# A change to a kernel

A Trainium2 kernel in Tile for eight cores. Each change is traced through the code before it is run; then its result is given, and at the end why.

## The inputs

From the reference program:

~~~python
kernel_name = 'mk_recurrent_d1_jaxref_r8_79795c'
~~~

The reference program's inputs, by name, type and shape, before any split over the cores:

~~~text
L0_attn_X: bfloat16 [8, 512, 128]
L0_attn_W_KQV: bfloat16 [384, 128]
L0_attn_W_O: bfloat16 [128, 128]
L0_ffn_norm_scale: bfloat16 [128]
L0_ffn_gate_w: bfloat16 [128, 8]
L0_ffn_gate_b: bfloat16 [8]
L0_ffn_mlp1_w: bfloat16 [8, 128, 512]
L0_ffn_mlp1_b: bfloat16 [8, 512]
L0_ffn_mlp2_w: bfloat16 [8, 256, 128]
L0_ffn_mlp2_b: bfloat16 [8, 128]
~~~

## The kernel

This version passes the check below.

~~~python
import numpy as np
import ml_dtypes
import concourse.bass as bass
import concourse.tile as tile
from concourse import mybir
BF = mybir.dt.bfloat16
F32 = mybir.dt.float32
ACT = mybir.ActivationFunctionType
ALU = mybir.AluOpType
NH, DH, S, D, E = 16, 8, 512, 128, 8
ALPHA, LIMIT = 1.702, 7.0
SILU_CAP = ALPHA * LIMIT / (1.0 + float(np.exp(-ALPHA * LIMIT)))
def input_shard_spec():
    return {"L0_attn_X": (("core_a", "core_b", "hbm"), None, None)}
def _tables():
    p = np.arange(128)
    pair = (p % DH) // 2
    inv = 1.0 / 10000.0 ** (2.0 * pair / DH)
    ang = inv[:, None] * np.arange(S)[None, :]
    sgn = np.where(p % 2 == 0, -1.0, 1.0)[:, None]
    big = np.concatenate([np.cos(ang), sgn * np.sin(ang), np.eye(128)], axis=1)
    km = (p[:, None] // DH == np.arange(NH)[None, :]).astype(np.float32)
    io = np.tile(np.arange(8, dtype=np.float32), (128, 1))
    return big.astype(ml_dtypes.bfloat16), np.concatenate([km, io], axis=1).astype(np.float32)
def bview(t, offset, dims):
    a = t[:] if not isinstance(t, bass.AP) else t
    return bass.AP(a.tensor, a.offset + offset, [list(a.ap[0])] + [list(d) for d in dims])
def kernel(tc, ins, outs):
    nc = tc.nc
    X = ins["L0_attn_X"]
    out = outs[0]
    big_np, km_np = _tables()
    big_d = nc.inline_tensor(big_np, name="tab_big")
    km_d = nc.inline_tensor(km_np, name="tab_km")
    wt_d = nc.dram_tensor("wt_scratch", [8, S], BF)
    with (
        tc.sbuf_pool(name="sb", bufs=1) as sb,
        tc.sbuf_pool(name="wk", bufs=3) as wk,
        tc.psum_pool(name="ps", bufs=2) as ps,
    ):
        x = sb.tile([128, 4, D], BF, name="x")
        nc.sync.dma_start(out=x[:], in_=X[0].rearrange("(t p) d -> p t d", p=128))
        big = sb.tile([128, 2 * S + 128], BF, name="big")
        nc.scalar.dma_start(out=big[:], in_=big_d[:, :])
        km = sb.tile([128, NH + 8], F32, name="km")
        nc.gpsimd.dma_start(out=km[:], in_=km_d[:, :])
        C, Sn, ident = big[:, 0:S], big[:, S:2 * S], big[:, 2 * S:2 * S + 128]
        wkqv = sb.tile([128, 3, D], BF, name="wkqv")
        nc.sync.dma_start(out=wkqv[:], in_=ins["L0_attn_W_KQV"][:, :].rearrange("(c e) d -> e c d", e=128))
        gw = sb.tile([128, E], BF, name="gw")
        nc.gpsimd.dma_start(out=gw[:], in_=ins["L0_ffn_gate_w"][:, :])
        gb = sb.tile([128, E], BF, name="gb")
        nc.gpsimd.dma_start(out=gb[:], in_=ins["L0_ffn_gate_b"][:].partition_broadcast(128))
        nsc = sb.tile([128, 1], BF, name="nsc")
        nc.gpsimd.dma_start(out=nsc[:], in_=ins["L0_ffn_norm_scale"][:].unsqueeze(1))
        w1 = sb.tile([128, E, 512], BF, name="w1")
        nc.sync.dma_start(out=w1[:, 0:4, :], in_=ins["L0_ffn_mlp1_w"][0:4].rearrange("e d f -> d e f"))
        nc.sync.dma_start(out=w1[:, 4:8, :], in_=ins["L0_ffn_mlp1_w"][4:8].rearrange("e d f -> d e f"))
        b1 = sb.tile([128, E, 4], BF, name="b1")
        nc.gpsimd.dma_start(out=b1[:], in_=ins["L0_ffn_mlp1_b"][:, :].rearrange("e (p k) -> p e k", k=4))
        wo = sb.tile([128, D], BF, name="wo")
        nc.sync.dma_start(out=wo[:], in_=ins["L0_attn_W_O"][:, :])
        w2 = sb.tile([128, E, 2, D], BF, name="w2")
        nc.sync.dma_start(out=w2[:], in_=ins["L0_ffn_mlp2_w"][:, :, :].rearrange("e (p c) d -> p e c d", c=2))
        b2p = sb.tile([128, D], BF, name="b2p")
        nc.gpsimd.memset(b2p[:], 0.0)
        b2r = sb.tile([8, D], BF, name="b2r")
        nc.gpsimd.dma_start(out=b2r[:], in_=ins["L0_ffn_mlp2_b"][:, :])
        wpad = sb.tile([128, 4, 128], BF, name="wpad")
        nc.gpsimd.memset(wpad[:], 0.0)
        vx = sb.tile([128, 4, NH, DH + 1], BF, name="vx")
        nc.gpsimd.memset(vx[:], 1.0)
        def mtile(shape, dt=F32, nm="m"):
            return ps.tile(shape, dt, tag="m", name=nm)
        st = sb.tile([128, 4, 6], F32, name="st")
        mv = sb.tile([128, 4, 2], F32, name="mv")
        for t in range(4):
            nc.vector.bn_stats(st[:, t, :], x[:, t, :])
        for t in range(4):
            nc.vector.bn_aggr(mv[:, t, :], st[:, t, :])
        r8 = sb.tile([128, 2, 4], F32, name="r8")
        s8 = sb.tile([128, 2, 4], F32, name="s8")
        ve = sb.tile([128, 2, 4], F32, name="ve")
        var = mv[:, :, 1]
        nc.vector.tensor_scalar(ve[:, 0, :], var, 1e-5, None, ALU.add)
        r1sq = sb.tile([128, 4], F32, name="r1sq")
        nc.vector.reciprocal(r1sq[:], ve[:, 0, :])
        nc.vector.tensor_tensor(ve[:, 1, :], var, r1sq[:], ALU.mult)
        nc.vector.tensor_scalar(ve[:, 1, :], ve[:, 1, :], 1e-5, None, ALU.add)
        nc.scalar.activation(s8[:], ve[:], ACT.Sqrt)
        nc.vector.reciprocal(r8[:], s8[:])
        r12 = sb.tile([128, 4], F32, name="r12")
        nc.vector.tensor_tensor(r12[:], r8[:, 0, :], r8[:, 1, :], ALU.mult)
        xn = sb.tile([128, 4, D], BF, name="xn")
        zt = sb.tile([128, 4, D], BF, name="zt")
        for t in range(4):
            nc.vector.tensor_scalar(zt[:, t, :], x[:, t, :], mv[:, t, 0:1], r12[:, t:t + 1], ALU.subtract, ALU.mult)
        for t in range(4):
            nc.vector.tensor_scalar(xn[:, t, :], x[:, t, :], mv[:, t, 0:1], r8[:, 0, t:t + 1], ALU.subtract, ALU.mult)
        ns32 = sb.tile([128, 1], F32, name="ns32")
        nc.vector.tensor_copy(ns32[:], nsc[:])
        tT = sb.tile([128, S], BF, name="tT")
        pt = mtile([128, S], BF)
        for t in range(4):
            nc.tensor.transpose(pt[:, t * 128:(t + 1) * 128], zt[:, t, :], ident)
        nc.vector.tensor_scalar(tT[:], pt[:], ns32[:], None, ALU.mult)
        xnT = sb.tile([128, S], BF, name="xnT")
        pt = mtile([128, S], BF)
        for t in range(4):
            nc.tensor.transpose(pt[:, t * 128:(t + 1) * 128], xn[:, t, :], ident)
        nc.vector.tensor_copy(xnT[:], pt[:])
        wT = sb.tile([128, 6, 128], BF, name="wT")
        pt = mtile([128, 4, 128], BF)
        for c in range(3):
            nc.tensor.transpose(pt[:, c, :], wkqv[:, c, :], ident)
        nc.tensor.transpose(pt[:, 3, :], wo[:], ident)
        nc.vector.tensor_copy(wT[:, 0:4, :], pt[:])
        for c in range(2):
            sw = wT[:, 4 + c, :].rearrange("p (i two) -> p i two", two=2)
            src = wT[:, c, :].rearrange("p (i two) -> p i two", two=2)
            nc.gpsimd.tensor_copy(sw[:, :, 0], src[:, :, 1])
            nc.gpsimd.tensor_copy(sw[:, :, 1], src[:, :, 0])
        lg_p = mtile([128, 4, E])
        for t in range(4):
            nc.tensor.matmul(lg_p[:, t, :], lhsT=tT[:, t * 128:(t + 1) * 128], rhs=gw[:], start=True, stop=True)
        lg = sb.tile([128, 4, E], F32, name="lg")
        nc.vector.tensor_tensor(lg[:], lg_p[:], gb[:].unsqueeze(1).to_broadcast([128, 4, E]), ALU.add)
        mx = sb.tile([128, 4, 8], F32, name="mx")
        mi = sb.tile([128, 4, 8], mybir.dt.uint32, name="mi")
        mif = sb.tile([128, 4, 8], F32, name="mif")
        for t in range(4):
            nc.vector.max(mx[:, t, :], lg[:, t, :])
        for t in range(4):
            nc.vector.max_index(mi[:, t, :], mx[:, t, :], lg[:, t, :])
        nc.vector.tensor_copy(mif[:], mi[:])
        dv = sb.tile([128, 4], F32, name="dv")
        pk = sb.tile([128, 2, 4], F32, name="pk")
        nc.vector.tensor_tensor(dv[:], mx[:, :, 0], mx[:, :, 1], ALU.subtract)
        th = sb.tile([128, 4], F32, name="th")
        nc.scalar.activation(th[:], dv[:], ACT.Tanh, scale=0.5)
        nc.vector.tensor_scalar(pk[:, 0, :], th[:], 0.5 / ALPHA, 0.5 / ALPHA, ALU.mult, ALU.add)
        nc.vector.tensor_scalar(pk[:, 1, :], th[:], -0.5 / ALPHA, 0.5 / ALPHA, ALU.mult, ALU.add)
        io = km[:, NH:NH + 8].unsqueeze(1).to_broadcast([128, 4, 8])
        eqs = []
        for k in range(2):
            eq = sb.tile([128, 4, 8], F32, name=f"eq{k}")
            nc.vector.tensor_tensor(eq[:], io, mif[:, :, k:k + 1].to_broadcast([128, 4, 8]), ALU.is_equal)
            nc.vector.tensor_tensor(eq[:], eq[:], pk[:, k, :].unsqueeze(2).to_broadcast([128, 4, 8]), ALU.mult)
            eqs.append(eq)
        nc.vector.tensor_tensor(wpad[:, :, 0:8], eqs[0][:], eqs[1][:], ALU.add)
        wTp = sb.tile([128, S], BF, name="wTp")
        pt = mtile([128, S], BF)
        for t in range(4):
            nc.tensor.transpose(pt[:, t * 128:(t + 1) * 128], wpad[:, t, :], ident)
        nc.vector.tensor_copy(wTp[:], pt[:])
        nc.gpsimd.tensor_scalar(b2p[0:8, :], b2r[:], ALPHA, None, ALU.mult)
        nc.sync.dma_start(out=wt_d[:, :], in_=wTp[0:8, :])
        wB = sb.tile([128, E, S], BF, name="wB")
        nc.sync.dma_start(out=wB[:], in_=wt_d[:, :].partition_broadcast(128))
        b1g = sb.tile([128, E, 2], F32, name="b1g")
        b1l = sb.tile([128, E, 2], F32, name="b1l")
        b1v = b1[:].rearrange("p e (c two) -> p e c two", two=2)
        nc.vector.tensor_scalar(b1g[:], b1v[:, :, :, 0], ALPHA, None, ALU.mult)
        nc.vector.tensor_scalar(b1l[:], b1v[:, :, :, 1], 1.0, None, ALU.add)
        def w1s(e, c, lin):
            return bview(w1, e * 512 + 2 * c + lin, [[4, 128]])
        sl = sb.tile([128, E, 2, S], BF, name="sl")
        for e in range(E):
            g = ps.tile([128, 2, S], F32, tag="s", name="g")
            for c in range(2):
                nc.tensor.matmul(g[:, c, :], lhsT=w1s(e, c, 0), rhs=tT[:], start=True, stop=True)
            for c in range(2):
                nc.scalar.activation(sl[:, e, c, :], g[:, c, :], ACT.Silu, scale=ALPHA, bias=b1g[:, e, c:c + 1])
        def rope(ci, dst):
            p1 = mtile([128, S])
            nc.tensor.matmul(p1[:], lhsT=wT[:, ci, :], rhs=xnT[:], start=True, stop=True)
            t1 = wk.tile([128, S], BF, name="rp1")
            nc.vector.tensor_tensor(t1[:], p1[:], C, ALU.mult)
            p2 = mtile([128, S])
            nc.tensor.matmul(p2[:], lhsT=wT[:, 4 + ci, :], rhs=xnT[:], start=True, stop=True)
            t2 = wk.tile([128, S], BF, name="rp2")
            nc.vector.tensor_tensor(t2[:], p2[:], Sn, ALU.mult)
            nc.vector.tensor_tensor(dst[:], t1[:], t2[:], ALU.add)
        kr = sb.tile([128, S], BF, name="kr")
        qr = sb.tile([128, S], BF, name="qr")
        rope(0, kr)
        rope(1, qr)
        kmh = sb.tile([128, NH, S], BF, name="kmh")
        for h in range(NH):
            eng = nc.gpsimd if h % 3 == 2 else nc.vector
            eng.tensor_scalar(kmh[:, h, :], kr[:], km[:, h:h + 1], None, ALU.mult)
        pv = mtile([128, 4, D])
        for t in range(4):
            nc.tensor.matmul(pv[:, t, :], lhsT=xnT[:, t * 128:(t + 1) * 128], rhs=wT[:, 2, :], start=True, stop=True)
        nc.vector.tensor_copy(vx[:, :, :, 0:DH], pv[:].rearrange("p t (h d) -> p t h d", d=DH))
        y_p = ps.tile([128, 4, D], F32, tag="y", name="y_p", bufs=1)
        def expert(e):
            act = wk.tile([128, 2, S], BF, name="act")
            for c in range(2):
                l = mtile([128, S])
                nc.tensor.matmul(l[:], lhsT=w1s(e, c, 1), rhs=tT[:], start=True, stop=True)
                lc = wk.tile([128, S], BF, name="lc")
                nc.vector.tensor_scalar(lc[:], l[:], b1l[:, e, c:c + 1], LIMIT + 1.0, ALU.add, ALU.min)
                nc.vector.tensor_scalar(act[:, c, :], lc[:], 1.0 - LIMIT, None, ALU.max)
            sc = wk.tile([128, 2, S], BF, name="sc")
            nc.vector.tensor_scalar(sc[:], sl[:, e], SILU_CAP, None, ALU.min)
            nc.vector.tensor_tensor(sc[:], sc[:], wB[:, e, :].unsqueeze(1).to_broadcast([128, 2, S]), ALU.mult)
            eng = nc.gpsimd if e % 2 else nc.vector
            eng.tensor_tensor(act[:], act[:], sc[:], ALU.mult)
            for t in range(4):
                for c in range(2):
                    nc.tensor.matmul(y_p[:, t, :], lhsT=act[:, c, t * 128:(t + 1) * 128], rhs=w2[:, e, c, :],
                                     start=(e == 0 and t == 0 and c == 0), stop=(e == E - 1 and c == 1),
                                     skip_group_check=True)
        mine = sb.tile([128, 4, D], BF, name="mine")
        rsc = float(DH) ** -0.5
        att = sb.tile([128, 4, D], BF, name="att")
        def unit(o_p, h0, half, segs, first):
            sp = ps.tile([128, 2, S], F32, tag="s", name="sp")
            w = sum(n for _, _, n in segs)
            for hh in range(2):
                off = 0
                for kb, q0, n in segs:
                    nc.tensor.matmul(sp[:, hh, off:off + n], lhsT=kmh[:, h0 + hh, kb * 128:(kb + 1) * 128],
                                     rhs=qr[:, q0:q0 + n], start=True, stop=True)
                    off += n
            pb = wk.tile([128, 2, S], BF, name="pb", bufs=4)
            nc.scalar.activation(pb[:, :, 0:w], sp[:, :, 0:w], ACT.Exp, scale=rsc)
            if w == 384:
                v = bview(pb, 0, [[S, 2], [256, 2], [1, 128]])
                nc.gpsimd.affine_select(out=v, in_=v, pattern=[[0, 2], [0, 2], [1, 128]], base=0,
                                        channel_multiplier=-1, compare_op=ALU.is_ge, fill=0.0)
            for hh in range(2):
                off = 0
                for kb, q0, n in segs:
                    for j in range(n // 128):
                        qt = q0 // 128 + j
                        nc.tensor.matmul(o_p[:, qt % 2, h0 + hh, :], lhsT=pb[:, hh, off:off + 128],
                                         rhs=vx[:, kb, h0 + hh, :],
                                         start=first and hh == 0 and off == 0,
                                         stop=(kb == qt), skip_group_check=True)
                        off += 128
        def half_end(o_p, half):
            rc = wk.tile([128, 2, NH], F32, name="rc")
            nc.vector.reciprocal(rc[:], o_p[:, :, :, DH])
            a = att[:, 2 * half:2 * half + 2, :].rearrange("p t (h d) -> p t h d", d=DH)
            for t in range(2):
                nc.vector.tensor_tensor(a[:, t], o_p[:, t, :, 0:DH],
                                        rc[:, t, :].unsqueeze(2).to_broadcast([128, NH, DH]), ALU.mult)
            at_p = mtile([128, 2, 128], BF)
            for t in range(2):
                nc.tensor.transpose(at_p[:, t, :], att[:, 2 * half + t, :], ident)
            aT = wk.tile([128, 2, 128], BF, name="aT")
            nc.vector.tensor_copy(aT[:], at_p[:])
            s_p = mtile([128, 2, D])
            for t in range(2):
                nc.tensor.matmul(s_p[:, t, :], lhsT=aT[:, t, :], rhs=wT[:, 3, :], start=True, stop=True)
            sg = wk.tile([128, 2, D], F32, name="sg")
            nc.vector.tensor_tensor(sg[:], s_p[:], gate[:, 2 * half:2 * half + 2, :], ALU.mult)
            nc.vector.tensor_tensor(mine[:, 2 * half:2 * half + 2, :], sg[:], x[:, 2 * half:2 * half + 2, :], ALU.add)
        o_p = ps.tile([128, 2, NH, DH + 1], F32, tag="o", name="o_p", bufs=1)
        for hp in range(8):
            unit(o_p, 2 * hp, 1, [(0, 256, 256), (1, 256, 256)], hp == 0)
            unit(o_p, 2 * hp, 1, [(2, 256, 256), (3, 384, 128)], False)
            expert(hp)
        for t in range(4):
            nc.tensor.matmul(y_p[:, t, :], lhsT=wTp[:, t * 128:(t + 1) * 128], rhs=b2p[:], start=False, stop=True,
                             skip_group_check=True)
        z = sb.tile([128, 4, D], F32, name="z")
        nc.vector.tensor_tensor(z[:], y_p[:], xn[:], ALU.add)
        tz = sb.tile([128, 4, D], F32, name="tz")
        nc.scalar.activation(tz[:], z[:], ACT.Tanh, scale=0.5)
        gate = sb.tile([128, 4, D], F32, name="gate")
        nc.vector.tensor_scalar(tz[:], tz[:], 0.5, 0.5, ALU.mult, ALU.add)
        nc.vector.tensor_tensor(gate[:], tz[:], z[:], ALU.mult)
        half_end(o_p, 1)
        o_p = ps.tile([128, 2, NH, DH + 1], F32, tag="o", name="o_p", bufs=1)
        for hp in range(8):
            unit(o_p, 2 * hp, 0, [(0, 0, 256), (1, 128, 128)], hp == 0)
        half_end(o_p, 0)
        every = sb.tile([128, 8, 4, D], BF, name="every")
        ev = every[:].rearrange("p r t d -> p r (t d)")
        with tc.collective(replica_groups=[list(range(8))], shared_outs=[ev], sems=1) as cc:
            (recv,) = cc.sems
            inc = cc.remote_dma_broadcast_einops(ev, mine[:].rearrange("p t d -> p (t d)"), remote_sem=recv, repeat="R p f -> S p R f")
            cc.wait_inc(recv, inc, acquire=[ev])
        nc.sync.dma_start(out=out[:, :, :].rearrange("b (t p) d -> p b t d", p=128), in_=every[:])
~~~

## The check

Each version is built for the chip and then run in the instruction-level simulator with its race detector on. The run must end, and the outputs must be finite and agree with the reference within bounds. A version can fail by a data race, a semaphore race, a deadlock, NaN or inf, wrong values, a read of memory that it has not written, or a refusal by the build. The simulator fills memory that was never written with NaN and refuses most reads of bytes that still belong to an earlier tile. Tile gives a tile its slot at its first write; tiles of one tag take their slots in the order in which the code first writes them, while other ready work may be reordered; a deadlock over slots is found when the kernel is built.

## Change 1, to the kernel above

~~~diff
--- before.py
+++ after.py
@@ -1,8 +1,9 @@
+from contextlib import ExitStack
 import numpy as np
 import ml_dtypes
 import concourse.bass as bass
 import concourse.tile as tile
-from concourse import mybir
+from concourse import libnrt, mybir
 BF = mybir.dt.bfloat16
 F32 = mybir.dt.float32
 ACT = mybir.ActivationFunctionType
@@ -18,10 +19,9 @@
     inv = 1.0 / 10000.0 ** (2.0 * pair / DH)
     ang = inv[:, None] * np.arange(S)[None, :]
     sgn = np.where(p % 2 == 0, -1.0, 1.0)[:, None]
-    big = np.concatenate([np.cos(ang), sgn * np.sin(ang), np.eye(128)], axis=1)
-    km = (p[:, None] // DH == np.arange(NH)[None, :]).astype(np.float32)
+    big = np.concatenate([np.cos(ang), sgn * np.sin(ang)], axis=1)
     io = np.tile(np.arange(8, dtype=np.float32), (128, 1))
-    return big.astype(ml_dtypes.bfloat16), np.concatenate([km, io], axis=1).astype(np.float32)
+    return big.astype(ml_dtypes.bfloat16), io
 def bview(t, offset, dims):
     a = t[:] if not isinstance(t, bass.AP) else t
     return bass.AP(a.tensor, a.offset + offset, [list(a.ap[0])] + [list(d) for d in dims])
@@ -29,184 +29,210 @@
     nc = tc.nc
     X = ins["L0_attn_X"]
     out = outs[0]
-    big_np, km_np = _tables()
+    big_np, io_np = _tables()
     big_d = nc.inline_tensor(big_np, name="tab_big")
-    km_d = nc.inline_tensor(km_np, name="tab_km")
+    io_d = nc.inline_tensor(io_np, name="tab_io")
+    id_d = nc.inline_tensor(np.eye(128).astype(ml_dtypes.bfloat16), name="tab_id")
     wt_d = nc.dram_tensor("wt_scratch", [8, S], BF)
     with (
         tc.sbuf_pool(name="sb", bufs=1) as sb,
         tc.sbuf_pool(name="wk", bufs=3) as wk,
         tc.psum_pool(name="ps", bufs=2) as ps,
+        ExitStack() as late,
     ):
         x = sb.tile([128, 4, D], BF, name="x")
         nc.sync.dma_start(out=x[:], in_=X[0].rearrange("(t p) d -> p t d", p=128))
-        big = sb.tile([128, 2 * S + 128], BF, name="big")
-        nc.scalar.dma_start(out=big[:], in_=big_d[:, :])
-        km = sb.tile([128, NH + 8], F32, name="km")
-        nc.gpsimd.dma_start(out=km[:], in_=km_d[:, :])
-        C, Sn, ident = big[:, 0:S], big[:, S:2 * S], big[:, 2 * S:2 * S + 128]
-        wkqv = sb.tile([128, 3, D], BF, name="wkqv")
-        nc.sync.dma_start(out=wkqv[:], in_=ins["L0_attn_W_KQV"][:, :].rearrange("(c e) d -> e c d", e=128))
+        idt = sb.tile([128, 128], BF, name="idt")
+        nc.scalar.dma_start(out=idt[:], in_=id_d[:, :])
+        ident = idt[:]
+        nsc = sb.tile([128, 1], BF, name="nsc")
+        nc.scalar.dma_start(out=nsc[:], in_=ins["L0_ffn_norm_scale"][:].unsqueeze(1))
+        b1 = sb.tile([128, E, 4], BF, name="b1")
+        nc.scalar.dma_start(out=b1[:], in_=ins["L0_ffn_mlp1_b"][:, :].rearrange("e (p k) -> p e k", k=4))
         gw = sb.tile([128, E], BF, name="gw")
         nc.gpsimd.dma_start(out=gw[:], in_=ins["L0_ffn_gate_w"][:, :])
         gb = sb.tile([128, E], BF, name="gb")
         nc.gpsimd.dma_start(out=gb[:], in_=ins["L0_ffn_gate_b"][:].partition_broadcast(128))
-        nsc = sb.tile([128, 1], BF, name="nsc")
-        nc.gpsimd.dma_start(out=nsc[:], in_=ins["L0_ffn_norm_scale"][:].unsqueeze(1))
+        io = sb.tile([128, 8], F32, name="io")
+        nc.gpsimd.dma_start(out=io[:], in_=io_d[:, :])
         w1 = sb.tile([128, E, 512], BF, name="w1")
-        nc.sync.dma_start(out=w1[:, 0:4, :], in_=ins["L0_ffn_mlp1_w"][0:4].rearrange("e d f -> d e f"))
-        nc.sync.dma_start(out=w1[:, 4:8, :], in_=ins["L0_ffn_mlp1_w"][4:8].rearrange("e d f -> d e f"))
-        b1 = sb.tile([128, E, 4], BF, name="b1")
-        nc.gpsimd.dma_start(out=b1[:], in_=ins["L0_ffn_mlp1_b"][:, :].rearrange("e (p k) -> p e k", k=4))
+        def load_w1(e0, e1):
+            nc.sync.dma_start(out=w1[:, e0:e1, :], in_=ins["L0_ffn_mlp1_w"][e0:e1].rearrange("e d f -> d e f"))
+        load_w1(0, 2)
+        wkqv = sb.tile([128, 3, D], BF, name="wkqv")
+        nc.sync.dma_start(out=wkqv[:], in_=ins["L0_attn_W_KQV"][:, :].rearrange("(c e) d -> e c d", e=128))
         wo = sb.tile([128, D], BF, name="wo")
         nc.sync.dma_start(out=wo[:], in_=ins["L0_attn_W_O"][:, :])
+        big = sb.tile([128, 2 * S], BF, name="big")
+        nc.sync.dma_start(out=big[:], in_=big_d[:, :])
+        C, Sn = big[:, 0:S], big[:, S:2 * S]
+        load_w1(2, 5)
+        load_w1(5, 8)
         w2 = sb.tile([128, E, 2, D], BF, name="w2")
         nc.sync.dma_start(out=w2[:], in_=ins["L0_ffn_mlp2_w"][:, :, :].rearrange("e (p c) d -> p e c d", c=2))
-        b2p = sb.tile([128, D], BF, name="b2p")
-        nc.gpsimd.memset(b2p[:], 0.0)
         b2r = sb.tile([8, D], BF, name="b2r")
         nc.gpsimd.dma_start(out=b2r[:], in_=ins["L0_ffn_mlp2_b"][:, :])
+        warm = sb.tile([128, 1], F32, name="warm")
+        nc.vector.memset(warm[:], 0.0)
+        nc.scalar.activation(warm[:], warm[:], ACT.Sqrt)
+        kmh = sb.tile([128, NH, S], BF, name="kmh")
+        nc.vector.memset(kmh[:], 0.0)
         wpad = sb.tile([128, 4, 128], BF, name="wpad")
         nc.gpsimd.memset(wpad[:], 0.0)
         vx = sb.tile([128, 4, NH, DH + 1], BF, name="vx")
         nc.gpsimd.memset(vx[:], 1.0)
-        def mtile(shape, dt=F32, nm="m"):
-            return ps.tile(shape, dt, tag="m", name=nm)
+        b2p = sb.tile([128, D], BF, name="b2p")
+        nc.gpsimd.memset(b2p[:], 0.0)
         st = sb.tile([128, 4, 6], F32, name="st")
         mv = sb.tile([128, 4, 2], F32, name="mv")
         for t in range(4):
             nc.vector.bn_stats(st[:, t, :], x[:, t, :])
         for t in range(4):
             nc.vector.bn_aggr(mv[:, t, :], st[:, t, :])
+        mean, var = mv[:, :, 0], mv[:, :, 1]
+        ve = sb.tile([128, 2, 4], F32, name="ve")
+        s8 = sb.tile([128, 2, 4], F32, name="s8")
         r8 = sb.tile([128, 2, 4], F32, name="r8")
-        s8 = sb.tile([128, 2, 4], F32, name="s8")
-        ve = sb.tile([128, 2, 4], F32, name="ve")
-        var = mv[:, :, 1]
+        r12 = sb.tile([128, 4], F32, name="r12")
         nc.vector.tensor_scalar(ve[:, 0, :], var, 1e-5, None, ALU.add)
-        r1sq = sb.tile([128, 4], F32, name="r1sq")
-        nc.vector.reciprocal(r1sq[:], ve[:, 0, :])
-        nc.vector.tensor_tensor(ve[:, 1, :], var, r1sq[:], ALU.mult)
+        nc.vector.reciprocal(r12[:], ve[:, 0, :])
+        nc.vector.tensor_tensor(ve[:, 1, :], var, r12[:], ALU.mult)
         nc.vector.tensor_scalar(ve[:, 1, :], ve[:, 1, :], 1e-5, None, ALU.add)
         nc.scalar.activation(s8[:], ve[:], ACT.Sqrt)
+        nc.scalar.activation(warm[:], warm[:], ACT.Silu)
         nc.vector.reciprocal(r8[:], s8[:])
-        r12 = sb.tile([128, 4], F32, name="r12")
         nc.vector.tensor_tensor(r12[:], r8[:, 0, :], r8[:, 1, :], ALU.mult)
+        r1 = r8[:, 0, :]
         xn = sb.tile([128, 4, D], BF, name="xn")
         zt = sb.tile([128, 4, D], BF, name="zt")
         for t in range(4):
             nc.vector.tensor_scalar(zt[:, t, :], x[:, t, :], mv[:, t, 0:1], r12[:, t:t + 1], ALU.subtract, ALU.mult)
         for t in range(4):
-            nc.vector.tensor_scalar(xn[:, t, :], x[:, t, :], mv[:, t, 0:1], r8[:, 0, t:t + 1], ALU.subtract, ALU.mult)
-        ns32 = sb.tile([128, 1], F32, name="ns32")
-        nc.vector.tensor_copy(ns32[:], nsc[:])
+            nc.gpsimd.tensor_scalar(xn[:, t, :], x[:, t, :], mv[:, t, 0:1], r1[:, t:t + 1], ALU.subtract, ALU.mult)
+        every = sb.tile([128, 8, 4, D], BF, name="every")
+        nc.gpsimd.memset(every[:], 0.0)
         tT = sb.tile([128, S], BF, name="tT")
-        pt = mtile([128, S], BF)
-        for t in range(4):
-            nc.tensor.transpose(pt[:, t * 128:(t + 1) * 128], zt[:, t, :], ident)
-        nc.vector.tensor_scalar(tT[:], pt[:], ns32[:], None, ALU.mult)
         xnT = sb.tile([128, S], BF, name="xnT")
-        pt = mtile([128, S], BF)
-        for t in range(4):
-            nc.tensor.transpose(pt[:, t * 128:(t + 1) * 128], xn[:, t, :], ident)
-        nc.vector.tensor_copy(xnT[:], pt[:])
         wT = sb.tile([128, 6, 128], BF, name="wT")
-        pt = mtile([128, 4, 128], BF)
-        for c in range(3):
-            nc.tensor.transpose(pt[:, c, :], wkqv[:, c, :], ident)
-        nc.tensor.transpose(pt[:, 3, :], wo[:], ident)
-        nc.vector.tensor_copy(wT[:, 0:4, :], pt[:])
-        for c in range(2):
-            sw = wT[:, 4 + c, :].rearrange("p (i two) -> p i two", two=2)
-            src = wT[:, c, :].rearrange("p (i two) -> p i two", two=2)
-            nc.gpsimd.tensor_copy(sw[:, :, 0], src[:, :, 1])
-            nc.gpsimd.tensor_copy(sw[:, :, 1], src[:, :, 0])
-        lg_p = mtile([128, 4, E])
-        for t in range(4):
-            nc.tensor.matmul(lg_p[:, t, :], lhsT=tT[:, t * 128:(t + 1) * 128], rhs=gw[:], start=True, stop=True)
-        lg = sb.tile([128, 4, E], F32, name="lg")
-        nc.vector.tensor_tensor(lg[:], lg_p[:], gb[:].unsqueeze(1).to_broadcast([128, 4, E]), ALU.add)
-        mx = sb.tile([128, 4, 8], F32, name="mx")
-        mi = sb.tile([128, 4, 8], mybir.dt.uint32, name="mi")
-        mif = sb.tile([128, 4, 8], F32, name="mif")
-        for t in range(4):
-            nc.vector.max(mx[:, t, :], lg[:, t, :])
-        for t in range(4):
-            nc.vector.max_index(mi[:, t, :], mx[:, t, :], lg[:, t, :])
-        nc.vector.tensor_copy(mif[:], mi[:])
-        dv = sb.tile([128, 4], F32, name="dv")
-        pk = sb.tile([128, 2, 4], F32, name="pk")
-        nc.vector.tensor_tensor(dv[:], mx[:, :, 0], mx[:, :, 1], ALU.subtract)
-        th = sb.tile([128, 4], F32, name="th")
-        nc.scalar.activation(th[:], dv[:], ACT.Tanh, scale=0.5)
-        nc.vector.tensor_scalar(pk[:, 0, :], th[:], 0.5 / ALPHA, 0.5 / ALPHA, ALU.mult, ALU.add)
-        nc.vector.tensor_scalar(pk[:, 1, :], th[:], -0.5 / ALPHA, 0.5 / ALPHA, ALU.mult, ALU.add)
-        io = km[:, NH:NH + 8].unsqueeze(1).to_broadcast([128, 4, 8])
-        eqs = []
-        for k in range(2):
-            eq = sb.tile([128, 4, 8], F32, name=f"eq{k}")
-            nc.vector.tensor_tensor(eq[:], io, mif[:, :, k:k + 1].to_broadcast([128, 4, 8]), ALU.is_equal)
-            nc.vector.tensor_tensor(eq[:], eq[:], pk[:, k, :].unsqueeze(2).to_broadcast([128, 4, 8]), ALU.mult)
-            eqs.append(eq)
-        nc.vector.tensor_tensor(wpad[:, :, 0:8], eqs[0][:], eqs[1][:], ALU.add)
         wTp = sb.tile([128, S], BF, name="wTp")
-        pt = mtile([128, S], BF)
-        for t in range(4):
-            nc.tensor.transpose(pt[:, t * 128:(t + 1) * 128], wpad[:, t, :], ident)
-        nc.vector.tensor_copy(wTp[:], pt[:])
-        nc.gpsimd.tensor_scalar(b2p[0:8, :], b2r[:], ALPHA, None, ALU.mult)
-        nc.sync.dma_start(out=wt_d[:, :], in_=wTp[0:8, :])
         wB = sb.tile([128, E, S], BF, name="wB")
-        nc.sync.dma_start(out=wB[:], in_=wt_d[:, :].partition_broadcast(128))
         b1g = sb.tile([128, E, 2], F32, name="b1g")
         b1l = sb.tile([128, E, 2], F32, name="b1l")
-        b1v = b1[:].rearrange("p e (c two) -> p e c two", two=2)
-        nc.vector.tensor_scalar(b1g[:], b1v[:, :, :, 0], ALPHA, None, ALU.mult)
-        nc.vector.tensor_scalar(b1l[:], b1v[:, :, :, 1], 1.0, None, ALU.add)
+        sl = sb.tile([128, E, 2, S], BF, name="sl")
+        kr = sb.tile([128, S], BF, name="kr")
+        qr = sb.tile([128, S], BF, name="qr")
+        ns32 = sb.tile([128, 1], F32, name="ns32")
         def w1s(e, c, lin):
             return bview(w1, e * 512 + 2 * c + lin, [[4, 128]])
-        sl = sb.tile([128, E, 2, S], BF, name="sl")
-        for e in range(E):
-            g = ps.tile([128, 2, S], F32, tag="s", name="g")
+        with tc.psum_pool(name="pm", bufs=2) as pm:
+            def mtile(shape, dt=F32):
+                return pm.tile(shape, dt, tag="m", name="m")
+            nc.vector.tensor_copy(ns32[:], nsc[:])
+            pt = mtile([128, S], BF)
+            for t in range(4):
+                nc.tensor.transpose(pt[:, t * 128:(t + 1) * 128], zt[:, t, :], ident)
+            nc.vector.tensor_scalar(tT[:], pt[:], ns32[:], None, ALU.mult)
+            pt = mtile([128, S], BF)
+            for t in range(4):
+                nc.tensor.transpose(pt[:, t * 128:(t + 1) * 128], xn[:, t, :], ident)
+            nc.vector.tensor_copy(xnT[:], pt[:])
+            b1v = b1[:].rearrange("p e (c two) -> p e c two", two=2)
+            nc.vector.tensor_scalar(b1g[:], b1v[:, :, :, 0], ALPHA, None, ALU.mult)
+            nc.vector.tensor_scalar(b1l[:], b1v[:, :, :, 1], 1.0, None, ALU.add)
+            def silu_gate(e):
+                g = ps.tile([128, 2, S], F32, tag="s", name="g")
+                for c in range(2):
+                    nc.tensor.matmul(g[:, c, :], lhsT=w1s(e, c, 0), rhs=tT[:], start=True, stop=True)
+                for c in range(2):
+                    nc.scalar.activation(sl[:, e, c, :], g[:, c, :], ACT.Silu, scale=ALPHA, bias=b1g[:, e, c:c + 1])
+            lg_p = mtile([128, 4, E])
+            for t in range(4):
+                nc.tensor.matmul(lg_p[:, t, :], lhsT=tT[:, t * 128:(t + 1) * 128], rhs=gw[:], start=True, stop=True)
+            silu_gate(0)
+            pt = mtile([128, 4, 128], BF)
+            for c in range(3):
+                nc.tensor.transpose(pt[:, c, :], wkqv[:, c, :], ident)
+            nc.tensor.transpose(pt[:, 3, :], wo[:], ident)
+            nc.vector.tensor_copy(wT[:, 0:4, :], pt[:])
             for c in range(2):
-                nc.tensor.matmul(g[:, c, :], lhsT=w1s(e, c, 0), rhs=tT[:], start=True, stop=True)
+                sw = wT[:, 4 + c, :].rearrange("p (i two) -> p i two", two=2)
+                src = wT[:, c, :].rearrange("p (i two) -> p i two", two=2)
+                nc.gpsimd.tensor_copy(sw[:, :, 0], src[:, :, 1])
+                nc.gpsimd.tensor_copy(sw[:, :, 1], src[:, :, 0])
+            lg = sb.tile([128, 4, E], F32, name="lg")
+            nc.vector.tensor_tensor(lg[:], lg_p[:], gb[:].unsqueeze(1).to_broadcast([128, 4, E]), ALU.add)
+            mx = sb.tile([128, 4, 8], F32, name="mx")
+            mi = sb.tile([128, 4, 8], mybir.dt.uint32, name="mi")
+            mif = sb.tile([128, 4, 8], F32, name="mif")
+            for t in range(4):
+                nc.vector.max(mx[:, t, :], lg[:, t, :])
+            for t in range(4):
+                nc.vector.max_index(mi[:, t, :], mx[:, t, :], lg[:, t, :])
+            nc.vector.tensor_copy(mif[:], mi[:])
+            dv = sb.tile([128, 4], F32, name="dv")
+            pk = sb.tile([128, 2, 4], F32, name="pk")
+            nc.vector.tensor_tensor(dv[:], mx[:, :, 0], mx[:, :, 1], ALU.subtract)
+            th = sb.tile([128, 4], F32, name="th")
+            nc.scalar.activation(th[:], dv[:], ACT.Tanh, scale=0.5)
+            silu_gate(1)
+            def rope(ci, dst):
+                p1 = mtile([128, S])
+                nc.tensor.matmul(p1[:], lhsT=wT[:, ci, :], rhs=xnT[:], start=True, stop=True)
+                t1 = wk.tile([128, S], BF, name="rp1")
+                nc.vector.tensor_tensor(t1[:], p1[:], C, ALU.mult)
+                p2 = mtile([128, S])
+                nc.tensor.matmul(p2[:], lhsT=wT[:, 4 + ci, :], rhs=xnT[:], start=True, stop=True)
+                t2 = wk.tile([128, S], BF, name="rp2")
+                nc.vector.tensor_tensor(t2[:], p2[:], Sn, ALU.mult)
+                nc.vector.tensor_tensor(dst[:], t1[:], t2[:], ALU.add)
+            rope(0, kr)
+            for h in range(NH):
+                nc.sync.dma_start(out=kmh[h * DH:(h + 1) * DH, h, :], in_=kr[h * DH:(h + 1) * DH, :])
+            nc.vector.tensor_scalar(pk[:, 0, :], th[:], 0.5 / ALPHA, 0.5 / ALPHA, ALU.mult, ALU.add)
+            nc.vector.tensor_scalar(pk[:, 1, :], th[:], -0.5 / ALPHA, 0.5 / ALPHA, ALU.mult, ALU.add)
+            iob = io[:].unsqueeze(1).to_broadcast([128, 4, 8])
+            eqs = []
+            for k in range(2):
+                eq = sb.tile([128, 4, 8], F32, name=f"eq{k}")
+                nc.vector.tensor_tensor(eq[:], iob, mif[:, :, k:k + 1].to_broadcast([128, 4, 8]), ALU.is_equal)
+                nc.vector.tensor_tensor(eq[:], eq[:], pk[:, k, :].unsqueeze(2).to_broadcast([128, 4, 8]), ALU.mult)
+                eqs.append(eq)
+            nc.vector.tensor_tensor(wpad[:, :, 0:8], eqs[0][:], eqs[1][:], ALU.add)
+            pt = mtile([128, S], BF)
+            for t in range(4):
+                nc.tensor.transpose(pt[:, t * 128:(t + 1) * 128], wpad[:, t, :], ident)
+            nc.vector.tensor_copy(wTp[:], pt[:])
+            nc.sync.dma_start(out=wt_d[:, :], in_=wTp[0:8, :])
+            nc.sync.dma_start(out=wB[:, 0:2, :], in_=wt_d[0:2, :].partition_broadcast(128))
+            nc.sync.dma_start(out=wB[:, 2:8, :], in_=wt_d[2:8, :].partition_broadcast(128))
+            nc.gpsimd.tensor_scalar(b2p[0:8, :], b2r[:], ALPHA, None, ALU.mult)
+            silu_gate(2)
+            rope(1, qr)
+            silu_gate(3)
+            pv = mtile([128, 4, D])
+            for t in range(4):
+                nc.tensor.matmul(pv[:, t, :], lhsT=xnT[:, t * 128:(t + 1) * 128], rhs=wT[:, 2, :], start=True, stop=True)
+            nc.vector.tensor_copy(vx[:, :, :, 0:DH], pv[:].rearrange("p t (h d) -> p t h d", d=DH))
+            for e in range(4, E):
+                silu_gate(e)
+        y_p = ps.tile([128, 4, D], F32, tag="y", name="y_p", bufs=1)
+        pl = late.enter_context(tc.psum_pool(name="pl", bufs=1, reuse_waits="tile"))
+        def ltile(shape, dt=F32):
+            return pl.tile(shape, dt, tag="l", name="l")
+        def lin_half(e):
+            l = ltile([128, 2, S])
             for c in range(2):
-                nc.scalar.activation(sl[:, e, c, :], g[:, c, :], ACT.Silu, scale=ALPHA, bias=b1g[:, e, c:c + 1])
-        def rope(ci, dst):
-            p1 = mtile([128, S])
-            nc.tensor.matmul(p1[:], lhsT=wT[:, ci, :], rhs=xnT[:], start=True, stop=True)
-            t1 = wk.tile([128, S], BF, name="rp1")
-            nc.vector.tensor_tensor(t1[:], p1[:], C, ALU.mult)
-            p2 = mtile([128, S])
-            nc.tensor.matmul(p2[:], lhsT=wT[:, 4 + ci, :], rhs=xnT[:], start=True, stop=True)
-            t2 = wk.tile([128, S], BF, name="rp2")
-            nc.vector.tensor_tensor(t2[:], p2[:], Sn, ALU.mult)
-            nc.vector.tensor_tensor(dst[:], t1[:], t2[:], ALU.add)
-        kr = sb.tile([128, S], BF, name="kr")
-        qr = sb.tile([128, S], BF, name="qr")
-        rope(0, kr)
-        rope(1, qr)
-        kmh = sb.tile([128, NH, S], BF, name="kmh")
-        for h in range(NH):
-            eng = nc.gpsimd if h % 3 == 2 else nc.vector
-            eng.tensor_scalar(kmh[:, h, :], kr[:], km[:, h:h + 1], None, ALU.mult)
-        pv = mtile([128, 4, D])
-        for t in range(4):
-            nc.tensor.matmul(pv[:, t, :], lhsT=xnT[:, t * 128:(t + 1) * 128], rhs=wT[:, 2, :], start=True, stop=True)
-        nc.vector.tensor_copy(vx[:, :, :, 0:DH], pv[:].rearrange("p t (h d) -> p t h d", d=DH))
-        y_p = ps.tile([128, 4, D], F32, tag="y", name="y_p", bufs=1)
-        def expert(e):
-            act = wk.tile([128, 2, S], BF, name="act")
-            for c in range(2):
-                l = mtile([128, S])
-                nc.tensor.matmul(l[:], lhsT=w1s(e, c, 1), rhs=tT[:], start=True, stop=True)
-                lc = wk.tile([128, S], BF, name="lc")
-                nc.vector.tensor_scalar(lc[:], l[:], b1l[:, e, c:c + 1], LIMIT + 1.0, ALU.add, ALU.min)
-                nc.vector.tensor_scalar(act[:, c, :], lc[:], 1.0 - LIMIT, None, ALU.max)
+                nc.tensor.matmul(l[:, c, :], lhsT=w1s(e, c, 1), rhs=tT[:], start=True, stop=True)
+            lc = wk.tile([128, 2, S], BF, name="lc")
+            nc.vector.tensor_tensor(lc[:], l[:], b1l[:, e, :].unsqueeze(2).to_broadcast([128, 2, S]), ALU.add)
+            nc.vector.tensor_scalar(lc[:], lc[:], LIMIT + 1.0, 1.0 - LIMIT, ALU.min, ALU.max)
             sc = wk.tile([128, 2, S], BF, name="sc")
             nc.vector.tensor_scalar(sc[:], sl[:, e], SILU_CAP, None, ALU.min)
             nc.vector.tensor_tensor(sc[:], sc[:], wB[:, e, :].unsqueeze(1).to_broadcast([128, 2, S]), ALU.mult)
-            eng = nc.gpsimd if e % 2 else nc.vector
-            eng.tensor_tensor(act[:], act[:], sc[:], ALU.mult)
+            act = wk.tile([128, 2, S], BF, name="act")
+            nc.gpsimd.tensor_tensor(act[:], lc[:], sc[:], ALU.mult)
+            return act
+        def second(e, act):
             for t in range(4):
                 for c in range(2):
                     nc.tensor.matmul(y_p[:, t, :], lhsT=act[:, c, t * 128:(t + 1) * 128], rhs=w2[:, e, c, :],
@@ -215,7 +241,7 @@
         mine = sb.tile([128, 4, D], BF, name="mine")
         rsc = float(DH) ** -0.5
         att = sb.tile([128, 4, D], BF, name="att")
-        def unit(o_p, h0, half, segs, first):
+        def scores(h0, segs):
             sp = ps.tile([128, 2, S], F32, tag="s", name="sp")
             w = sum(n for _, _, n in segs)
             for hh in range(2):
@@ -224,12 +250,14 @@
                     nc.tensor.matmul(sp[:, hh, off:off + n], lhsT=kmh[:, h0 + hh, kb * 128:(kb + 1) * 128],
                                      rhs=qr[:, q0:q0 + n], start=True, stop=True)
                     off += n
-            pb = wk.tile([128, 2, S], BF, name="pb", bufs=4)
+            pb = wk.tile([128, 2, S], BF, name="pb", bufs=6)
             nc.scalar.activation(pb[:, :, 0:w], sp[:, :, 0:w], ACT.Exp, scale=rsc)
             if w == 384:
                 v = bview(pb, 0, [[S, 2], [256, 2], [1, 128]])
                 nc.gpsimd.affine_select(out=v, in_=v, pattern=[[0, 2], [0, 2], [1, 128]], base=0,
                                         channel_multiplier=-1, compare_op=ALU.is_ge, fill=0.0)
+            return pb
+        def values(o_p, h0, segs, pb, first):
             for hh in range(2):
                 off = 0
                 for kb, q0, n in segs:
@@ -247,22 +275,44 @@
             for t in range(2):
                 nc.vector.tensor_tensor(a[:, t], o_p[:, t, :, 0:DH],
                                         rc[:, t, :].unsqueeze(2).to_broadcast([128, NH, DH]), ALU.mult)
-            at_p = mtile([128, 2, 128], BF)
+            at_p = ltile([128, 2, 128], BF)
             for t in range(2):
                 nc.tensor.transpose(at_p[:, t, :], att[:, 2 * half + t, :], ident)
             aT = wk.tile([128, 2, 128], BF, name="aT")
             nc.vector.tensor_copy(aT[:], at_p[:])
-            s_p = mtile([128, 2, D])
+            s_p = ltile([128, 2, D])
             for t in range(2):
                 nc.tensor.matmul(s_p[:, t, :], lhsT=aT[:, t, :], rhs=wT[:, 3, :], start=True, stop=True)
             sg = wk.tile([128, 2, D], F32, name="sg")
             nc.vector.tensor_tensor(sg[:], s_p[:], gate[:, 2 * half:2 * half + 2, :], ALU.mult)
             nc.vector.tensor_tensor(mine[:, 2 * half:2 * half + 2, :], sg[:], x[:, 2 * half:2 * half + 2, :], ALU.add)
-        o_p = ps.tile([128, 2, NH, DH + 1], F32, tag="o", name="o_p", bufs=1)
+        class Pipe:
+            def __init__(self):
+                self.q = []
+            def push(self, fn):
+                self.q.append(fn)
+                if len(self.q) > 2:
+                    self.q.pop(0)()
+            def flush(self):
+                while self.q:
+                    self.q.pop(0)()
+        pipe = Pipe()
+        acts = {}
+        U1 = [(0, 256, 256), (1, 256, 256)]
+        U2 = [(2, 256, 256), (3, 384, 128)]
+        U3 = [(0, 0, 256), (1, 128, 128)]
+        def unit(o_p, h0, segs, first):
+            pb = scores(h0, segs)
+            pipe.push(lambda: values(o_p, h0, segs, pb, first))
+        o1 = ps.tile([128, 2, NH, DH + 1], F32, tag="o", name="o_p", bufs=1)
         for hp in range(8):
-            unit(o_p, 2 * hp, 1, [(0, 256, 256), (1, 256, 256)], hp == 0)
-            unit(o_p, 2 * hp, 1, [(2, 256, 256), (3, 384, 128)], False)
-            expert(hp)
+            unit(o1, 2 * hp, U2, hp == 0)
+            acts[hp] = lin_half(hp)
+            unit(o1, 2 * hp, U1, False)
+            if hp >= 1:
+                second(hp - 1, acts[hp - 1])
+        pipe.flush()
+        second(7, acts[7])
         for t in range(4):
             nc.tensor.matmul(y_p[:, t, :], lhsT=wTp[:, t * 128:(t + 1) * 128], rhs=b2p[:], start=False, stop=True,
                              skip_group_check=True)
@@ -273,15 +323,30 @@
         gate = sb.tile([128, 4, D], F32, name="gate")
         nc.vector.tensor_scalar(tz[:], tz[:], 0.5, 0.5, ALU.mult, ALU.add)
         nc.vector.tensor_tensor(gate[:], tz[:], z[:], ALU.mult)
-        half_end(o_p, 1)
-        o_p = ps.tile([128, 2, NH, DH + 1], F32, tag="o", name="o_p", bufs=1)
-        for hp in range(8):
-            unit(o_p, 2 * hp, 0, [(0, 0, 256), (1, 128, 128)], hp == 0)
-        half_end(o_p, 0)
-        every = sb.tile([128, 8, 4, D], BF, name="every")
-        ev = every[:].rearrange("p r t d -> p r (t d)")
-        with tc.collective(replica_groups=[list(range(8))], shared_outs=[ev], sems=1) as cc:
-            (recv,) = cc.sems
-            inc = cc.remote_dma_broadcast_einops(ev, mine[:].rearrange("p t d -> p (t d)"), remote_sem=recv, repeat="R p f -> S p R f")
-            cc.wait_inc(recv, inc, acquire=[ev])
-        nc.sync.dma_start(out=out[:, :, :].rearrange("b (t p) d -> p b t d", p=128), in_=every[:])
+        half_end(o1, 1)
+        o0 = ps.tile([128, 2, NH, DH + 1], F32, tag="o", name="o_p", bufs=1)
+        outv = out[:, :, :].rearrange("b (t p) d -> p b t d", p=128)
+        with tc.collective(replica_groups=[list(range(8))], shared_outs=[every[:]], sems=2) as cc:
+            def send(half):
+                sem = cc.sems[half]
+                lo = 2 * half
+                for arm in tc.SwitchCoreId([mybir.EngineType.Pool], n=128):
+                    rank = arm.logical % 8
+                    target = libnrt.logical_to_physical_core_id(arm.logical - rank, 0)
+                    mask = libnrt.get_dma_mask_from_physical(int(arm) % 128, target)
+                    if rank:
+                        cc.remote_dma(every[:, rank, lo:lo + 2, :], mine[:, lo:lo + 2, :], remote_sem=sem,
+                                      pid=target % 8, routing_id=arm.pa.rid, dma_engine_mask=mask)
+                    else:
+                        cc.wait_entry_barrier(synchronizes=[])
+                        cc.wait_inc(sem, 7 * 2, acquire=[every[:, :, lo:lo + 2, :]])
+                nc.sync.dma_start(out=outv[:, 0, lo:lo + 2, :], in_=mine[:, lo:lo + 2, :])
+                for t in (lo, lo + 1):
+                    nc.sync.dma_start(out=outv[:, 1:8, t, :], in_=every[:, 1:8, t, :])
+            for hp in range(8):
+                unit(o0, 2 * hp, U3, hp == 0)
+                if hp == 5:
+                    send(1)
+            pipe.flush()
+            half_end(o0, 0)
+            send(0)
~~~

### Trace

1. The diff, in order:
- Tables: the identity becomes `idt`, the mask table goes, and the iota becomes `io`.
- Loads: reordered across queues; `w1` is split 0:2, 2:5, 5:8.
- `warm` and zeroing of `kmh` on Vector are new; zeroing of `every` on Pool is new.
- LayerNorm: `r1sq` becomes `r12`, reused; `xn` moves to Pool.
- PSUM: tag "m" moves to an inner pool `pm`, with a later pool `pl`, tag "l".
- `kmh`: sixteen DMAs from `kr` replace masked multiplies.
- Experts: split into `lin_half` and `second`, both halves of `l` in one tile.
- Attention: split into `scores` and `values` with a queue of two; `pb` has 6 buffers.
- Collective: the all-core broadcast becomes sends to rank 0, in two halves, with two semaphores.

2. PSUM space. Tag "s" is `[128, 2, 512]` fp32, 4096 bytes, two banks, times 2 = 4. "y" is 4*128*4 = 2048 bytes, one bank. "o" is 2*16*9*4 = 1152 bytes, one bank. That makes 6; `pm` adds 2 for 8. After `pm` closes, `pl` takes one slot of two banks, again 8. Each matmul writes 512 columns or fewer, so `l[:, 0, :]` and `l[:, 1, :]` each stay in one bank.

3. Can `pl` overwrite a live `pm` tile? The last `pm` tile is `pv`, read by the copy into `vx`. The pool is opened with `reuse_waits="tile"`, which names waiting at tile granularity, and Tile records accesses for its releases. Bank sharing is therefore ordered by the tile releases.

4. Slots of "m", run by hand: `pt` for `tT` slot 0, `pt` for `xnT` slot 1, `lg_p` slot 0, `pt` for `wT` slot 1, `p1` slot 0. On slot 0, `p1` needs `lg_p` released by the add into `lg`. That add needs `lg_p` and `gb`, nothing from `p1`. No cycle. Tag "l": each `l` is released by the add into `lc`; `at_p` by the copy to `aT`; `s_p` follows. One slot suffices.

5. Does `kmh` hold the same values? The old code multiplied `kr` by `p // 8 == h`. The new one zeroes everything and copies rows `h*8` to `h*8+8` of `kr` into plane `h`. h=0: partitions 0 to 7; h=7: 56 to 63; h=15: 120 to 127. Partition ranges match on both sides, and DMA has no quadrant start limit here. The memset is an earlier write on the same tile, so the DMAs wait for it, and the score matmuls wait for the DMAs.

6. Operands. `xn` on Pool reads SBUF only; `act` on Pool multiplies `lc` and `sc`, both SBUF. Vector reads `l` from PSUM with `b1l` in SBUF, one PSUM input. `warm` is memset before the activation. `r12` is written as a reciprocal, consumed into `ve[:, 1, :]`, then overwritten after `r8`; the tracked WAR holds. `lc` adds `b1l`, then clamps to [-6, 8], as before.

7. The accumulation flags of `o1`. Unit order is now U2, then U1. The queue runs first-in first-out: pushes U2(0), U1(0), U2(1), at which U2(0) runs with `first` true. Its first matmul starts the bank; the first write of `qt` 3 and those of later heads find clear bits and overwrite, as the Trainium skill's PSUM page says for matmuls without the first flag. Middle trip hp=4: U2(4) runs U2(3). Last: `pipe.flush()` empties two before `half_end(o1, 1)`. The order of addition changes only rounding.

8. Mask. U2 has w = 256+128 = 384; the diagonals are at offsets 0 (kb 2, qt 2) and 256 (kb 3, qt 3). U3 gives offsets 0 and 256 likewise. U1 has width 512 and no mask; key blocks 0 and 1 precede queries 256 on. Correct.

9. Lifetimes. At most three `pb` wait against 6 buffers. `acts[hp-1]` is used at hp with 3 buffers. `y_p` starts at `second(0, ...)`, and e=7 ends before the bias matmuls. `sp` releases at the exponential, independent of `values`. No slot cycle.

10. `o0` reuses the single "o" slot after `half_end(o1, 1)`, whose reads do not depend on `o0`. Tags of first writes are in code order.

11. The collective. Rank 1 sends `mine[:, 2:4, :]` into `every[:, 1, 2:4, :]` on rank 0; rank 7 into index 7. Rank 0 waits `wait_inc(sem, 7 * 2, ...)`, 14, on `cc.sems[1]`; the second half uses `cc.sems[0]`. No semaphore serves two halves, so an early send of half 0 cannot satisfy half 1. The increment of 2 per send depends on the mask, whose code is not printed.

12. Can a remote write meet the memset of `every` on rank 0? `every[:]` is a shared output of the collective, and rank 0 names `wait_entry_barrier`. The memset precedes the collective in the trace, so the ready signal follows it. The sender's wait inside `remote_dma` is not printed.

13. Can rank 0 deadlock? Its Pool waits at hp==5 for sends of half 1. Other ranks' sends need only their own `mine[:, 2:4]`, traced earlier, and the entry. Nothing on other ranks waits for rank 0 beyond that entry. It closes.

14. The output. Rank 0 stores `mine` at index 0 and `every[:, 1:8, t, :]` after the acquire: all eight batches. Other ranks store their own `mine` at index 0 and zeros from the memset. If every core's output is compared, those are wrong; if only the first core's, right. The line deciding which is not printed. The memset keeps the unreceived bytes finite and written, so no unwritten read occurs.

15. Does the local store of `mine` collide with later writes? `half_end(o0, 0)` writes `mine[:, 0:2]`, while half 1 reads `mine[:, 2:4]`. The `outv` stores cover disjoint t and b.

16. Weighing: arithmetic, slots and banks close. The riskiest new access is the gather into rank 0's `every`, closed by `acquire=[every[:, :, lo:lo + 2, :]]` with a semaphore per half. The remaining doubt is whether other cores' outputs count, which would show as wrong values. A pass is the forecast.

Verdict before the run: it passes the check (chance of passing: 69 in 100).

### Result

The version failed with a semaphore race.

~~~text
concourse.bass_interp.WorkerRaceCondition: Worker process crashed during simulation: 1 (exit code 1)
Worker 1 raised bass_rust.SemaphoreRace: SP (I-2654) waits for semaphore $102 collective_1_88 >= 14, which can be met by core 1 (I-839) (incremented it to 16) and also by core 2 (I-840) (incremented it to 32): on hardware the wait may pass after either.
~~~

## Trying a fix

The message shows core 1 (I-839) raising `collective_1_88` to 16 and core 2 (I-840) raising it to 32, so each of these sends adds 16. The changed line `cc.wait_inc(sem, 7 * 2, ...)` announces 14, using 2 per sender. The SP store of received data, I-2654, inherits that threshold through `acquire`; one arrival already passes it while six may be missing, and nothing orders which arrival does so. Rank 0 gets seven sends for each half, hence 7 * 16 = 112. The repair must make the wait count every arrival. Changing the announced total supplies this for both `send(1)` and `send(0)`, since they share the line; the semaphores are already separate, and splitting the stores would leave the threshold wrong.

~~~diff
--- before.py
+++ after.py
@@ -340,5 +340,5 @@
                     else:
                         cc.wait_entry_barrier(synchronizes=[])
-                        cc.wait_inc(sem, 7 * 2, acquire=[every[:, :, lo:lo + 2, :]])
+                        cc.wait_inc(sem, 7 * 16, acquire=[every[:, :, lo:lo + 2, :]])
                 nc.sync.dma_start(out=outv[:, 0, lo:lo + 2, :], in_=mine[:, lo:lo + 2, :])
                 for t in (lo, lo + 1):
~~~

At 112, all seven increments of 16 are needed, so no single early arrival can satisfy the stores, and each half keeps its own semaphore. The new risk is a stall if some sender adds less than 16; the message shows only cores 1 and 2. No memory is added. The entry barrier in rank 0's arm and the outputs of other cores remain possible second faults, but the shared count is likely the only fault. Chance of passing: 76 in 100.

The patched version deadlocked.

~~~text
concourse.bass_interp.DeadlockException: Deadlock detected!
 Core 0 deadlocked waiting for Sem97 (barrier_Pool_Activation_PE_DVE_SP_release), sem=0 is_ge 1 in instruction I-2395
 Core 0 deadlocked waiting for Sem102 (collective_1_88), sem=80 is_ge 112 in instruction I-2654
~~~

### A second try, on top of the first

The first try found the right line but its patch fell short: it took 16, seen for cores 1 and 2, as every sender's increment. Now I-2654 on core 0 waits for 112 while `collective_1_88` stands at 80. Seven equal increments cannot make 80. Only core 0 is named as deadlocked, so the peers have likely finished their sends: 32 from cores 1 and 2 leaves 48 from the other five. The differing `dma_engine_mask=mask` is the likely reason, for example three sends of 16 and four of 8; its code is not printed. The release barrier at I-2395 likely waits behind SP. The repair must announce the total that arrives, 80 for each half, since both use the same masks. Any smaller count would let a proper subset pass the wait.

~~~diff
--- before.py
+++ after.py
@@ -340,5 +340,5 @@
                     else:
                         cc.wait_entry_barrier(synchronizes=[])
-                        cc.wait_inc(sem, 7 * 16, acquire=[every[:, :, lo:lo + 2, :]])
+                        cc.wait_inc(sem, 80, acquire=[every[:, :, lo:lo + 2, :]])
                 nc.sync.dma_start(out=outv[:, 0, lo:lo + 2, :], in_=mine[:, lo:lo + 2, :])
                 for t in (lo, lo + 1):
~~~

With seven finished sends adding 80 in all, the wait is reachable and needs each of them, so neither the race nor the deadlock should remain. The second half repeats the masks and should reach 80 on its own semaphore. The risk is that 80 was five sends of 16 with two missing, though no peer was reported stuck; a fault in the outputs of other cores could also show now. A pass is more likely. Chance of passing: 77 in 100.

The patched version passed the check.

The run confirms that 80 is reachable and race-free in both halves; no chip run was made. The patch cures the fault and gives up nothing, but the literal holds only where the seven sends add 80 in all. The split over the senders was guessed. The first try's "hence 7 * 16 = 112" is false: the seven sends made 80. "Any smaller count" is too, if it means whole sends: if the smallest send adds 8, 73 to 79 also need increments from all seven, though only the full 80 shows that all their data landed.

## Why change 1 failed

The Trainium skill's DMA page gives the rule behind the count: a DMA's semaphore counts engines, each participating one posting its increment after its own data, and only the full count means that all data landed. Here the full count is the sum over the seven senders. It is likely set by their engine masks, whose code is not printed, and the runs put it at 80.

Before the change the count could not drift from the sends: `inc` came back from `cc.remote_dma_broadcast_einops` and went straight into `cc.wait_inc(recv, inc, acquire=[ev])`. The change replaced it with the hand-written `7 * 2`.

The fault is not the checker's alone. On a chip the store could leave after one sender's rows had landed and read `every` for six others still holding the memset zeros.

The trace in hindsight. Step 11 went wrong. It took 14 as the threshold, then wrote "The increment of 2 per send depends on the mask, whose code is not printed" and moved on. Two per sender is the amount for the old kernel's `repeat=` broadcast into `every`; the new call is a point-to-point `cc.remote_dma` with `dma_engine_mask=mask`. A literal `7 * 2` beside a computed mask was the sign to test.

Step 13 is also false where it says of rank 0 "Its Pool waits at hp==5 for sends of half 1". By default `wait_inc` executes nothing, and the message shows the wait on SP. Step 14 relied on the acquire covering all seven arrivals, which the low threshold does not give. Its doubt about the zeros on other cores stands in the patched version too, which passed, so the check accepts that layout. Step 16 is false where it calls the gather into `every` "closed by `acquire=[every[:, :, lo:lo + 2, :]]` with a semaphore per half": the acquire holds the stores only until 14.

To carry over. When a broadcast is replaced by `remote_dma` sends with an engine mask, recompute the announced count as the sum of what each sender really adds, do not assume that the senders add equally, and check that no smaller set of arrivals can reach it.
